# A change to a kernel

A Trainium2 kernel in Tile. Each change is traced through the code before it is run; then its result is given, and at the end why.

## The inputs

The reference program's inputs, by name, type and shape:

~~~text
x: float32 [4, 512, 512]
ctx_2048: float32 [4, 512, 512]
g_xattn: float32 [2]
g_ffn: float32 [2]
L0_xattn_w: float32 [512]
L0_xattn_u: float32 [512]
L0_ffn_w1: float32 [2048, 512]
L0_ffn_w2: float32 [2048, 512]
L0_ffn_w3: float32 [512, 2048]
L1_xattn_wq: float32 [512, 512]
L1_xattn_bq: float32 [512]
L1_xattn_wkv: float32 [1024, 512]
L1_xattn_bkv: float32 [1024]
L1_xattn_wp: float32 [512, 512]
L1_xattn_bp: float32 [512]
L1_ffn_gamma: float32 [512]
L1_ffn_W: float32 [512, 512]
~~~

## The kernel

This version passes the check below. Parts that the changes do not touch are left out, as marked.

~~~python
import math
from itertools import groupby
from contextlib import ExitStack
import concourse.bass as bass
import concourse.tile as tile
from concourse import mybir
from concourse.masks import make_identity
from concourse._compat import with_exitstack
F32 = mybir.dt.float32
F32R = mybir.dt.float32r
BF16 = mybir.dt.bfloat16
I8 = mybir.dt.int8
# ... lines 13 to 16 left out
PSUM = bass.MemoryType.PSUM
DRAM = bass.MemoryType.DRAM
P = 128
# ... lines 20 to 24 left out
def kernel_body(
    ctx: ExitStack,
# ... lines 27 to 42 left out
    gamma: bass.AP,
    wf: bass.AP,
    out: bass.AP,
):
    nc = tc.nc
    NB, T, D = x.shape
    FF = w1.shape[0]
    NT, NC, NF = T // P, D // P, FF // D
    NH, DH = 16, 32
    NP = NH // 2
    QSCALE = 1.0 / math.sqrt(DH)
    GS = 64
    ROWS = 3
    NG = D // GS
# ... lines 57 to 63 stand in the diff
    dr = ctx.enter_context(tc.tile_pool(name="scratch", bufs=1, space=DRAM))
    ident = cp.tile([P, P], F32, name="ident")
    make_identity(nc, ident)
    identb = cp.tile([P, P], BF16, name="identb")
    nc.vector.tensor_copy(identb, ident)
    ones = cp.tile([P, P], F32, name="ones")
    nc.gpsimd.memset(ones, 1.0)
    comb = cp.tile([P, 2, DH], F32, name="comb")
    for i in range(2):
        nc.vector.tensor_tensor(
            comb[:, i, :],
            ident[:, 2 * DH * i : 2 * DH * i + DH],
            ident[:, 2 * DH * i + DH : 2 * DH * (i + 1)],
            ALU.add,
# ... lines 78 to 91 left out
    gamma_b = cp.tile([P, D], F32, name="gamma_b")
    sq = cp.tile([P, NC], F32, name="sq")
    swp_b = cp.tile([P, D], F32, name="swp_b")
    coef = cp.tile([P, 4], F32, name="coef")
    wD = [[dr.tile([P, NC, D], F32, name=f"wD{m}_{f}") for f in range(NF)] for m in range(3)]
    cD = [dr.tile([P, NC, T], F32, name=f"cD{b}") for b in range(NB)]
    kD = [[dr.tile([2, P, T], F32, name=f"kD{b}_{g}") for g in range(NC)] for b in range(NB)]
    vD = [dr.tile([P, NT, D], F32, name=f"vD{b}") for b in range(NB)]
    qD = [[dr.tile([2, P, T], F32, name=f"qD{b}_{g}") for g in range(NC)] for b in range(NB)]
    def psum_tile(name, tag, dtype=F32):
        pool, bufs = psum["now"]
        return pool.tile([P, D], dtype, name=name, tag=tag, bufs=bufs[tag])
    def bank(name, dtype=F32):
        return psum_tile(name, "m", dtype)
# ... lines 106 to 114 left out
    def in_turn(ins):
        if "on" in turn:
            if "ahead" in turn:
                behind(ins, turn["ahead"])
            turn["last"] = ins
        return ins
    def next_turn():
        if "last" in turn:
            turn["ahead"] = turn["last"]
    def matmul(*args, **kwargs):
        return in_turn(nc.tensor.matmul(*args, **kwargs))
    def transpose(*args):
        return in_turn(nc.tensor.transpose(*args))
    def blocks(a):
        return a.rearrange("p (c q) -> p c q", q=P)
    def bcast(row):
        return row.unsqueeze(0).to_broadcast([P, row.shape[0]])
    def columns(row):
        return row.rearrange("(c p) -> p c", p=P)
    def rsqrt(v, n):
# ... lines 135 to 137 left out
        nc.vector.tensor_scalar(
            y.bitcast(I32), half, -1.0, float(0x5F3759DF), ALU.mult, ALU.add
        )
        for _ in range(3):
# ... lines 142 to 145 left out
            nc.vector.scalar_tensor_tensor(y2, t, 1.5, y, ALU.add, ALU.mult)
            y = y2
        return y
    def layernorm(xb, rms=False, tiles=range(NT), pinned=False):
        n = len(tiles)
        mv = sm.tile([P, n, 2], F32, name="mv", tag="mv")
        for i, t in enumerate(tiles):
# ... lines 153 to 158 left out
        if rms:
            nc.vector.tensor_scalar(v, mv[:, :, 1], LN_EPS, RMS_EPS, ALU.add, ALU.mult)
            nc.vector.tensor_tensor(v, v, mv[:, :, 1], ALU.add)
        else:
            nc.vector.tensor_scalar(v, mv[:, :, 1], LN_EPS, None, ALU.add)
        y = rsqrt(v, n)
        r = sm.tile([P, 2, n], F32, name="ln_r", tag="ln_r", bufs=6)
        nc.vector.tensor_copy(r[:, 0, :], y)
        nc.vector.scalar_tensor_tensor(r[:, 1, :], mv[:, :, 0], -1.0, y, ALU.mult, ALU.mult)
        return {t: (r[:, 0, i : i + 1], r[:, 1, i : i + 1]) for i, t in enumerate(tiles)}
    def centred(dst, xb, r, t):
        nc.scalar.activation(dst, xb[:, t, :], AF.Identity, bias=r[t][1], scale=r[t][0])
    def centred_aside(dst, xb, r, t):
        nc.gpsimd.tensor_scalar(dst, xb[:, t, :], r[t][0], r[t][1], ALU.mult, ALU.add)
    def absmax(dst, src):
        nc.vector.tensor_reduce(dst, src, AX.X, ALU.max, apply_absolute_value=True)
    def quantise(dst, src, rscale, lo, hi=127.0):
        nc.vector.tensor_scalar(src, src, rscale, hi, ALU.mult, ALU.min)
        nc.vector.tensor_scalar(src, src, lo, MAGIC, ALU.max, ALU.add)
        nc.vector.tensor_scalar(dst, src, MAGIC, None, ALU.subtract)
    def int8_scale(s, r, amax):
        nc.vector.tensor_scalar(s, amax, 1.0 / 127.0, 1e-8, ALU.mult, ALU.max)
        nc.vector.reciprocal(r, s)
    def rounded(src, r):
        nc.scalar.activation(src, src, AF.Identity, bias=magic[:, 0:1], scale=r)
    def transposed_rows(dst, src):
        pt = bank("qr_ps")
        for c in range(NC):
            transpose(pt[:, c * P : (c + 1) * P], src[:, c * P : (c + 1) * P], ident)
        nc.scalar.activation(dst, blocks(pt), AF.Identity, bias=magic[:, 1:2])
# ... lines 189 to 195 stand in the diff
                went = next(chain, None) is not None or went
                next_turn()
            if went:
                yield
    def split(half, src, bias):
        nc.scalar.activation(half[:, 0, :], src, AF.Identity, bias=bias)
        nc.vector.scalar_tensor_tensor(
            half[:, 1, :], src, bias, half[:, 0, :].bitcast(F32), ALU.add, ALU.subtract
        )
    def vectors():
        for i, g in enumerate((g_xattn, g_ffn)):
            nc.sync.dma_start(out=gates[:, 2 * i : 2 * i + 2], in_=bcast(g))
        nc.scalar.activation(gates, gates, AF.Tanh)
# ... lines 209 to 215 left out
    class Weights:
        def __init__(self, pool):
            self.pool = pool
            self.raw, self.sign, self.wT, self.ints = {}, {}, {}, {}
            self.asum = cp.tile([P, 3, NF, NC], F32, name="asum")
            self.sp = cp.tile([P, NC], F32, name="sp")
        def load(self, key, src):
            wn = self.pool.tile([P, NC, D], F32, name="wn", tag="wn", bufs=2)
            nc.sync.dma_start(out=wn, in_=src.rearrange("(j p) c -> p j c", p=P))
            self.raw[key] = wn
        def transposed(self, src, dst, alternate):
            for c in range(NC):
                pt = bank("wt_ps", BF16)
                for j in range(NC):
                    transpose(
                        pt[:, j * P : (j + 1) * P], src[:, j, c * P : (c + 1) * P], identb
                    )
                if (c + alternate) % 2:
                    nc.scalar.copy(dst(c), pt)
                else:
                    nc.vector.tensor_copy(dst(c), pt)
# ... lines 237 to 248 left out
        def signs(self, m, f, sums=True):
            sg = self.pool.tile([P, NC, D], BF16, name="sg", tag="sg", bufs=2)
# ... lines 251 to 256 left out
        def turned(self, m, f):
            wT = ring.tile([P, NC, D], F32R, name="wT", tag="w")
            self.transposed(self.sign.pop((m, f)), lambda c: wT[:, c, :], m + f)
            nc.sync.dma_start(out=wD[m][f], in_=wT.bitcast(F32))
            self.wT[m, f] = wT
# ... lines 262 to 267 left out
        def mean(self, m):
            s = sm.tile([P, 1], F32, name="asum1", tag="asum1")
            nc.vector.tensor_reduce(
                s, self.asum[:, m].rearrange("p f j -> p (f j)"), AX.X, ALU.add
            )
            return self.mean_abs(s, FF * D)
        def up_scales(self):
            nc.vector.tensor_scalar(coef[:, 0:1], self.mean(0), 0.5, None, ALU.mult)
            nc.vector.tensor_tensor(coef[:, 1:2], coef[:, 0:1], self.mean(1), ALU.mult)
        def down_scale(self):
            nc.vector.tensor_tensor(coef[:, 2:3], self.mean(2), gates[:, 2:3], ALU.mult)
        def rounded(self, key):
# ... lines 280 to 282 left out
            s = sq if key == "q" else self.sp
            r = sm.tile([P, NC], F32, name="w_r", tag="w_r")
            int8_scale(s, r, am)
            wi = self.pool.tile([P, NC, D], BF16, name="wi", tag="sg", bufs=2)
# ... lines 287 to 291 left out
        def ternary_sums(self):
            wn = self.raw["f"]
            part = sm.tile([P, GS], F32, name="w_part", tag="w_part", bufs=1)
            self.fsum = fsum = cp.tile([P, 1], F32, name="fsum")
            pieces = wn.rearrange("p j c -> p (j c)").rearrange("p (a c) -> p a c", a=GS)
            nc.vector.tensor_reduce(part, pieces, AX.X, ALU.add, apply_absolute_value=True)
            nc.vector.tensor_reduce(fsum, part, AX.X, ALU.add)
        def ternary(self):
            wn = self.raw.pop("f")
            mf = self.mean_abs(self.fsum, D * D)
            nc.vector.tensor_scalar(mf, mf, 1e-5, None, ALU.add)
            nc.vector.tensor_scalar(
                coef[:, 3:4], mf, gates[:, 3:4], 1.0 / 127.0, ALU.mult, ALU.mult
# ... lines 305 to 307 left out
            wi = self.pool.tile([P, NC, D], BF16, name="wi", tag="sg", bufs=2)
            for j in range(NC):
                quantise(wi[:, j, :], wn[:, j, :], rf, -1.0, 1.0)
            self.ints["f"] = wi
        def ints_turned(self, key):
            dst = {"q": wqT, "p": wpT, "f": wfT}[key]
            self.transposed(self.ints.pop(key), lambda c: dst[:, c, :], 0)
        def output_scales(self):
            pb = bank("pb_ps")
            for j in range(NC):
                full = self.pool.tile([P, P], F32, name="w_full", tag="w_full")
                nc.vector.tensor_copy(full, self.sp[:, j : j + 1].to_broadcast([P, P]))
                transpose(pb[:, j * P : (j + 1) * P], full, ident)
# ... lines 321 to 332 stand in the diff
        def transposed(self, dst, src):
            pt = bank("ct_ps")
            for c in range(NC):
                transpose(pt[:, c * P : (c + 1) * P], src[:, c * P : (c + 1) * P], ident)
            nc.scalar.copy(dst, blocks(pt))
        def fetch(self, b):
            if b < 2:
                cn = [
                    ff.tile([P, 2, D], F32, name="cn", tag=("xp", "hr")[b], bufs=3 - b)
                    for _ in range(2)
                ]
            else:
                whole = self.pool.tile([P, NC, D], F32, name="cn", tag="wn", bufs=2)
# ... lines 346 to 350 left out
        def load(self, b):
            if b == 1:
                cT = self.second
            else:
                cT = self.pool.tile([P, NC, T], F32, name=f"cT{b}", tag="cT")
            self.cT[b] = cT
            for t in range(NT):
# ... lines 358 to 361 left out
        def weights(self, i):
            wn = ring.tile([P, NC, D], F32, name="wkv_n", tag="w")
            half = wkv[i * D : (i + 1) * D, :]
            nc.sync.dma_start(out=wn, in_=half.rearrange("(j p) c -> p j c", p=P))
            self.raw.append(wn)
            if i:
                return
            with nc.allow_non_contiguous_dma(reason="a short vector, once"):
                nc.sync.dma_start(out=self.bkc, in_=columns(bkv[0:D]))
            nc.sync.dma_start(out=self.bv_b, in_=bcast(bkv[D : 2 * D]))
        def weights_turned(self, i):
            wn = self.raw[i]
            for j in range(NC):
                at = i * D + j * P
                self.transposed(self.wkvT[:, :, at : at + P], wn[:, j, :])
        def keys_values(self, b, tag):
            cT = self.cT[b]
            for g in range(NC):
                kp = psum_tile("k_ps", tag)
# ... lines 381 to 388 left out
                half = self.pool.tile([P, 2, T], F32R, name="k_half", tag="k_half", bufs=2)
                split(half, kp, self.bkc[:, g : g + 1])
                nc.sync.dma_start(
                    out=kD[b][g].rearrange("i p t -> p i t"), in_=half.bitcast(F32)
                )
                yield
            for t in range(NT):
                vp = psum_tile("v_ps", tag)
                for c in range(NC):
                    matmul(
                        vp,
                        lhsT=cT[:, c, t * P : (t + 1) * P],
                        rhs=self.wkvT[:, c, D : 2 * D],
# ... lines 402 to 408 stand in the diff
    def load_batch(b):
        xb = st.tile([P, NT, D], F32, name=f"xb{b}", tag="xb")
        rows = x[b].rearrange("(t p) d -> p t d", p=P)
        if b:
            nc.sync.dma_start(out=xb, in_=rows)
        else:
            for t in range(NT):
                nc.sync.dma_start(out=xb[:, t, :], in_=rows[:, t, :])
        return xb
    def wkv_layer(b, xb):
        kT = wk.tile([P, NC, T], F32, name=f"wk_k{b}", tag="wk_k")
# ... lines 420 to 423 left out
        for t in range(NT):
            xn = wk.tile([P, D], F32, name="wk_xn", tag="wk_v")
            centred(xn, xb, r, t)
            yield
            pt = bank("wk_ps")
            for c in range(NC):
                transpose(pt[:, c * P : (c + 1) * P], xn[:, c * P : (c + 1) * P], ident)
            nc.scalar.copy(kT[:, :, t * P : (t + 1) * P], blocks(pt))
        def chunk(c):
            def row(name):
                if b == 0 and c % 2:
                    return ff.tile([P, T + 1], F32, name=name, tag="ff_a", bufs=3)
                return wk.tile([P, T + 1], F32, name=name, tag=name)
            if b < 2:
                v = context.cT[b][:, c, :]
            else:
                v = wk.tile([P, T], F32, name="wk_v", tag="wk_v")
# ... lines 441 to 445 left out
            nc.vector.tensor_tensor_scan(
                o[:, 1:], w_c.to_broadcast([P, T]), k, NEG_INF, ALU.add, ALU.max
            )
            if b == 0:
                e = ring.tile([P, 4, T], F32, name="wk_e", tag="w")
            else:
                e = wk.tile([P, 4, T], F32, name="wk_e", tag="wk_e")
            z = row("wk_p")[:, 0:T]
            nc.gpsimd.tensor_tensor(z, k, o[:, 0:T], ALU.subtract)
            for i, (sign, at) in enumerate(((1.0, u_c), (-1.0, w_c), (-1.0, u_n), (1.0, w_n))):
                nc.scalar.activation(e[:, i, :], z, AF.Relu, bias=at, scale=sign)
            nc.scalar.activation(e, e, AF.Exp, scale=-1.0)
            yield True
            A, E2, E, A2 = (e[:, i, :] for i in range(4))
            q = row("wk_q")
            p = row("wk_p")
            nc.gpsimd.memset(q[:, 0:1], 0.0)
# ... lines 463 to 488 stand in the diff
        s = sm.tile([P, NG], F32, name="qg_s", tag="qg_s")
        absmax(s, grouped(src))
        nc.vector.tensor_scalar(s, s, 1e-5, 1.0 / 127.0, ALU.max, ALU.mult)
        r = sm.tile([P, NG], F32, name="qg_r", tag="qg_r")
        nc.vector.reciprocal(r, s)
        qi = ff.tile([P, D], I8, name="qg_i", tag="qg_i", bufs=1)
        nc.vector.tensor_tensor(
            grouped(qi), grouped(src), r.unsqueeze(2).to_broadcast([P, NG, GS]), ALU.mult
        )
        qb = ff.tile([P, D], BF16, name="qg_b", tag="qg_b", bufs=1)
# ... lines 499 to 503 left out
    def parts(src, tag, bufs, pool=None):
        pt = bank("tp_ps")
        for c in range(NC):
            transpose(pt[:, c * P : (c + 1) * P], src[:, c * P : (c + 1) * P], ident)
        part = (pool or ff).tile([P, 2, D], F32R, name=tag, tag=tag, bufs=bufs)
        nc.scalar.copy(part[:, 0, :], pt)
        nc.vector.tensor_tensor(
            part[:, 1, :], pt, part[:, 0, :].bitcast(F32), ALU.subtract
        )
        return part
    def ffn_layer(xb, made=None):
        r = layernorm(xb)
        xparts, wT, hparts, acc, hidden = {}, {}, {}, {}, {}
        size = NT if made else NT // 2
        def inputs(t):
            xn = ff.tile([P, D], F32, name="ff_xn", tag="ff_a", bufs=3)
            centred(xn, xb, r, t)
            hidden[t] = quantised(xn)
        def inputs_parts(t):
            last = t == 3 and made
            xparts[t] = parts(hidden.pop(t), "xp", 1 if last else 3, made.pool if last else None)
        def weights(m, f):
            if made:
                wT[m, f] = made.wT.pop((m, f))
            else:
                wT[m, f] = ring.tile([P, NC, D], F32R, name="wT", tag="w")
                nc.sync.dma_start(out=wT[m, f].bitcast(F32), in_=wD[m][f])
        def up(t, f, i):
            hp = psum_tile("ff_hp", "hp")
            part = xparts[t]
            for c in range(NC):
                for n in range(2):
                    matmul(
                        hp,
                        lhsT=part[:, n, c * P : (c + 1) * P],
                        rhs=wT[i, f][:, c, :],
                        start=(c == 0 and n == 0),
# ... lines 541 to 551 stand in the diff
        def down(t, f):
            if f == 0:
                acc[t] = psum_tile("ff_acc", "acc")
            part = hparts.pop((t, f))
            for c in range(NC):
                for n in range(2):
                    matmul(
                        acc[t],
                        lhsT=part[:, n, c * P : (c + 1) * P],
                        rhs=wT[2, f][:, c, :],
                        start=(f == 0 and c == 0 and n == 0),
                        stop=(f == NF - 1 and c == NC - 1 and n == 1),
                    )
            if f == NF - 1:
                xt = xb[:, t, :]
                nc.vector.scalar_tensor_tensor(
                    xt, acc.pop(t), coef[:, 2:3], xt, ALU.mult, ALU.add
                )
        units = [
            (size * k + i, f) for k in range(NT // size) for f in range(NF) for i in range(size)
        ]
        for t in range(size):
            if t == 3:
                inputs_parts(0)
                yield
            inputs(t)
            yield
        for t in range(1 if size > 3 else 0, size):
            inputs_parts(t)
# ... lines 581 to 616 stand in the diff
        alone = b == NB - 1
        if b not in whole:
            whole[b] = (
                pool.tile([P, NC, T], BF16, name="at_xqT", tag="at_xqT", bufs=1),
                pool.tile([P, T], F32, name="at_sxb", tag="at_sxb", bufs=1),
                pool.tile([P, NT, D], F32, name="at_o", tag="at_o", bufs=1),
            )
        xqT, sxb, o_all = whole[b]
        def row(name, dtype=F32):
            return pool.tile([P, D], dtype, name=name, tag="at_row", bufs=ROWS)
        def prepared(t, r):
# ... lines 628 to 633 stand in the diff
            full = row("at_full")[:, 0:P]
            nc.gpsimd.tensor_scalar(full, ones, s[:, 0:1], None, ALU.mult)
            yield True
            transposed_rows(xqT[:, :, t * P : (t + 1) * P], xn)
            sp = bank("sx_ps")[:, 0:P]
            transpose(sp, full, ident)
            nc.scalar.copy(sxb[:, t * P : (t + 1) * P], sp)
            nc.gpsimd.tensor_tensor(xb[:, t, :], xb[:, t, :], bp_b, ALU.add)
            yield True
        for t in tiles[::2]:
            r = layernorm(xb, tiles=range(t, t + 2))
            yield from in_steps([prepared(t, r), prepared(t + 1, r)], 1)
        qR, kR, V, PT, sums, made, lanes, out_s = {}, {}, {}, {}, {}, {}, {}, {}
        def rows(a):
            return slice(DH * a, DH * (a + 1))
        def project(g):
# ... lines 650 to 665 left out
            nc.vector.scalar_tensor_tensor(
                half[1], q, bias, half[0].bitcast(F32), ALU.add, ALU.subtract
# ... lines 668 to 670 left out
        def stack(dst, src, order):
            for a, i in enumerate(order):
# ... lines 673 to 678 left out
        def fetch_keys(p):
            kR[p] = pool.tile([P, 2, T], F32R, name="at_kR", tag="at_kR")
            stack(kR[p], kD[b][p // 2][:, pair(p), :], (0, 1, 0, 1))
        def fetch_queries(k):
            p, h = units[k]
            qR[k] = pool.tile([P, 2, 2 * P], F32R, name="at_qR", tag="at_qR", bufs=3)
            at = lo + 2 * P * h
            stack(qR[k], qD[b][p // 2][:, pair(p), at : at + 2 * P], (0, 0, 1, 1))
        def fetch_values(g):
            V[g] = pool.tile([P, NT, P], F32, name="at_V", tag="at_V")
            nc.sync.dma_start(out=V[g], in_=vD[b][:, :, g * P : (g + 1) * P])
        units = [(p, h) for p in range(NP) for h in range(len(tiles) // 2)]
        def scores(k, i, t):
            p, h = units[k]
# ... lines 693 to 699 stand in the diff
            nm = sm.tile([P, 1], F32, name="at_nm", tag="at_nm", bufs=8)
            nc.vector.tensor_reduce(nm, sp, AX.X, ALU.max, negate=True)
            lanes[k, i, t] = pool.tile([P, T], F32, name="at_P", tag="at_P", bufs=6)
            nc.scalar.activation(
                lanes[k, i, t],
                sp,
                AF.Exp,
                bias=nm,
                accum_out=sums[k][:, t, i : i + 1],
# ... lines 709 to 715 stand in the diff
                transpose(pt[:, m * P : (m + 1) * P], w[:, m * P : (m + 1) * P], ident)
            dst = PT[k][:, i, :, t * P : (t + 1) * P]
            if alone and i:
                made[k] = nc.vector.tensor_copy(dst, blocks(pt))
            else:
                made[k] = nc.scalar.copy(dst, blocks(pt))
        def values(k):
            p, h = units[k]
            acc = bank("o_ps")[:, 0 : 2 * P]
            for m in range(2):
                for i in range(2):
                    for a in range(2):
                        mm = matmul(
                            acc[rows(2 * i + a), :],
                            lhsT=V[p // 2][:, 2 * a + m, rows(2 * (p % 2) + i)],
                            rhs=PT[k][:, i, 2 * a + m, :],
                            start=(m == 0),
                            stop=(m == 1),
                        )
                        behind(mm, made[k])
            del PT[k]
            out_s[k] = pool.tile([P, 2 * P], F32, name="at_os", tag="at_os", bufs=1)
            nc.scalar.copy(out_s[k], acc)
        def collect(k):
            p, h = units[k]
            os = out_s.pop(k)
            pt = bank("ot_ps")[:, 0:P]
            for t in range(2):
                matmul(
                    pt[:, t * 64 : (t + 1) * 64],
                    lhsT=os[:, t * P : (t + 1) * P],
                    rhs=comb.rearrange("p i d -> p (i d)"),
                    start=True,
                    stop=True,
                )
            rt = sm.tile([P, 2, 2], F32, name="at_rt", tag="at_rt")
            nc.vector.reciprocal(rt, sums.pop(k))
            at = tiles[0] + 2 * h
            nc.vector.tensor_tensor(
                o_all[:, at : at + 2, p * 64 : p * 64 + 64].rearrange(
                    "p t (i d) -> p t i d", d=DH
                ),
                pt.rearrange("p (t i d) -> p t i d", i=2, d=DH),
                rt.unsqueeze(3).to_broadcast([P, 2, 2, DH]),
                ALU.mult,
            )
        project(0)
        fetch_keys(0)
        fetch_values(0)
        fetch_queries(0)
        yield
        project(1)
        fetch_queries(1)
# ... lines 769 to 799 stand in the diff
        def project_out(t):
            s = sm.tile([P, 2], F32, name="at_s", tag="at_s")
            o = o_all[:, t, :]
            absmax(s[:, 0:1], o)
            int8_scale(s[:, 0:1], s[:, 1:2], s[:, 0:1])
            rounded(o, s[:, 1:2])
            yield True
            oqT = pool.tile([P, NC, P], BF16, name="at_oqT", tag="at_oqT")
            transposed_rows(oqT, o)
            yield True
            pp = bank("p_ps")
            for c in range(NC):
                matmul(
                    pp, lhsT=oqT[:, c, :], rhs=wpT[:, c, :], start=(c == 0), stop=(c == NC - 1)
                )
            y = row("at_y")
            nc.vector.scalar_tensor_tensor(y, pp, s[:, 0:1], swp_b, ALU.mult, ALU.mult)
# ... lines 817 to 826 stand in the diff
        if r is None:
            r = layernorm(xb, rms=True, tiles=[t])
        xn = pool.tile([P, D], F32, name="tf_xn", tag="at_row", bufs=ROWS)
# ... lines 830 to 835 stand in the diff
        nc.vector.tensor_scalar(s[:, 1:2], s[:, 1:2], 127.0, None, ALU.mult)
        nc.vector.tensor_tensor(s[:, 2:3], s[:, 0:1], coef[:, 3:4], ALU.mult)
        rounded(xn, s[:, 1:2])
        yield True
        xT = pool.tile([P, NC, P], BF16, name="tf_xT", tag="at_oqT")
        transposed_rows(xT, xn)
        yield True
        fp = bank("f_ps")
        for c in range(NC):
            matmul(fp, lhsT=xT[:, c, :], rhs=wfT[:, c, :], start=(c == 0), stop=(c == NC - 1))
        xt = xb[:, t, :]
        nc.vector.scalar_tensor_tensor(xt, fp, s[:, 2:3], xt, ALU.mult, ALU.add)
        nc.sync.dma_start(out=out[b, t * P : (t + 1) * P, :], in_=xt)
        yield True
    def ternary_layer(b, xb, pool):
        r = layernorm(xb, rms=True)
        yield from in_steps([ternary(b, xb, pool, t, r) for t in range(NT)], 1)
    def next_batch(b):
        xs[b] = load_batch(b)
        yield
        yield from wkv_layer(b, xs[b])
    def late(make):
        yield from make()
    def place(line):
# ... lines 860 to 866 stand in the diff
        while lines:
            now = min(lines, key=place)
            if place(now) > until:
                return
            try:
                next(now["gen"])
                now["step"] += 1
                next_turn()
# ... lines 875 to 882 stand in the diff
        tc.tile_pool(name="boot_ps", bufs=1, space=PSUM) as boot_ps,
    ):
        psum["now"] = boot_ps, {"m": 2, "hp": 2, "acc": 4}
        context = Context(boot)
        made = Weights(boot)
        def event(place, *calls):
            def once():
                for call in calls:
                    call()
                yield
            line(once(), (place, place, 1))
        def at_us(us):
            return 0.3 * us / 88.0
        def at_unit(n):
            return 0.3 + 0.67 * n / 16.0
        xs[0] = load_batch(0)
        context.weights(0)
        context.fetch(0)
        vectors()
        context.weights(1)
        context.fetch(1)
# ... lines 904 to 910 stand in the diff
        event(at_us(34.0), lambda: context.weights_turned(1))
        event(at_us(53.0), lambda: context.load(1))
        line(
            context.keys_values(0, "acc"),
            (at_us(19.0), at_us(34.0), 4),
            (at_us(37.0), at_us(52.0), 4),
        )
        line(context.keys_values(1, "acc"), (at_us(55.0), at_us(87.0), 8))
        for k in range(2 * NF):
            f, m = divmod(k, 2)
            event(at_us(8.0 + 7.0 * k), lambda m=m, f=f: made.fetch(m, f))
            use = made.signs if f == 0 else made.magnitudes
# ... lines 923 to 929 stand in the diff
            (1, 1, 1.0, 2.2, 3.2),
            (2, 1, 1.6, 2.8, 3.6),
            (0, 2, 3.2, 4.2, 5.2),
            (1, 2, 5.0, 6.2, 7.2),
            (2, 2, 5.6, 6.8, 7.6),
            (0, 3, 7.2, 8.2, 9.2),
            (1, 3, 9.0, 10.2, 11.2),
            (2, 3, 9.6, 10.8, 11.6),
        ):
            event(at_unit(load), lambda m=m, f=f: made.fetch(m, f))
            event(at_unit(sign), lambda m=m, f=f: made.signs(m, f, m == 2))
            event(at_unit(end), lambda m=m, f=f: made.turned(m, f))
        event(at_unit(12.2), made.down_scale)
        for b, load, start in ((2, -0.7, 0.1), (3, 6.9, 8.3)):
            event(at_unit(load), lambda b=b: context.fetch(b))
            event(at_unit(start), lambda b=b: context.load(b))
            line(
                late(lambda b=b: context.keys_values(b, "m")),
                (at_unit(start + 0.2), at_unit(start + 7.4), 8),
            )
        for key, w, load in (("q", wq, 11.0), ("p", wp, 12.1), ("f", wf, 13.3)):
            event(at_unit(load), lambda key=key, w=w: made.load(key, w))
            if key == "f":
                event(at_unit(load + 0.8), made.ternary_sums)
                event(at_unit(load + 1.2), made.ternary)
            else:
                event(at_unit(load + 1.0), lambda key=key: made.rounded(key))
            event(at_unit(load + 2.0), lambda key=key: made.ints_turned(key))
        event(at_unit(14.7), made.output_scales)
        line(
# ... lines 960 to 973 stand in the diff
            early = (0.99, 1.0, 4) if b == 1 else (b - 0.19, b - 0.1, 3), (b - 0.08, b, 1)
# ... lines 975 to 995 stand in the diff
    "ctx_2048",
    "g_xattn",
    "g_ffn",
    "L0_xattn_w",
    "L0_xattn_u",
    "L0_ffn_w1",
    "L0_ffn_w2",
    "L0_ffn_w3",
    "L1_xattn_wq",
    "L1_xattn_bq",
# ... lines 1006 to 1012 left out
def kernel(**inputs):
    import numpy as _np
    import concourse.bacc as _bacc
    from concourse.bass_utils import run_bass_kernel_spmd as _run
    nc = _bacc.Bacc("TRN2", target_bir_lowering=False, num_devices=1)
    arrays, args = {}, []
    for name in _INS:
        a = _np.ascontiguousarray(inputs[name])
        arrays[f"in_{name}_dram"] = a
        args.append(
            nc.dram_tensor(
# ... lines 1024 to 1027 left out
    args.append(nc.dram_tensor("out_0_dram", shape, F32, kind="ExternalOutput").ap())
# ... lines 1029 to 1032 left out
~~~

## The check

Each version is built for the chip and then run in the instruction-level simulator with its race detector on. The run must end, and the outputs must be finite and agree with the reference within bounds. A version can fail by a data race, a semaphore race, a deadlock, NaN or inf, wrong values, a read of memory that it has not written, or a refusal by the build. The simulator fills memory that was never written with NaN and refuses most reads of bytes that still belong to an earlier tile. Tile gives a tile its slot at its first write; tiles of one tag take their slots in the order in which the code first writes them, while other ready work may be reordered; a deadlock over slots is found when the kernel is built.

## Change 1, to the kernel above

~~~diff
--- before.py
+++ after.py
@@ -57,7 +57,7 @@
     cp = ctx.enter_context(tc.tile_pool(name="const", bufs=1))
     st = ctx.enter_context(tc.tile_pool(name="state", bufs=4))
     sm = ctx.enter_context(tc.tile_pool(name="small", bufs=4))
-    ring = ctx.enter_context(tc.tile_pool(name="ring", bufs=4))
+    ring = ctx.enter_context(tc.tile_pool(name="ring", bufs=5))
     ff = ctx.enter_context(tc.tile_pool(name="ffn", bufs=2))
     wk = ctx.enter_context(tc.tile_pool(name="wkv", bufs=1))
     psum = {}
@@ -189,7 +189,7 @@
     def in_steps(chains, delay):
         ahead = []
         for j, chain in enumerate(chains):
-            ahead += [(k + delay * j, -j, chain) for k in range(6)]
+            ahead += [(k + delay * j, -j, chain) for k in range(8)]
         for _, group in groupby(sorted(ahead, key=lambda a: a[:2]), key=lambda a: a[0]):
             went = False
             for _, _, chain in group:
@@ -321,12 +321,11 @@
             nc.vector.tensor_scalar(swp_b, pb, gates[:, 1:2], None, ALU.mult)
             nc.sync.dma_start(out=bp_b, in_=bcast(bp))
             nc.vector.tensor_scalar(bp_b, bp_b, gates[:, 1:2], None, ALU.mult)
-            nc.sync.dma_start(out=gamma_b, in_=bcast(gamma))
     class Context:
         def __init__(self, pool):
             self.pool = pool
             self.bkc = pool.tile([P, NC], F32, name="bkc")
-            self.bv_b = pool.tile([P, D], F32, name="bv_b")
+            self.bv_b = gamma_b
             self.wkvT = pool.tile([P, NC, 2 * D], F32, name="wkvT")
             self.cT, self.cn, self.raw = {}, {}, []
             self.second = st.tile([P, NC, T], F32, name="cT1", tag="xb")
@@ -402,7 +401,7 @@
                         start=(c == 0),
                         stop=(c == NC - 1),
                     )
-                V = self.pool.tile([P, D], F32, name="V", tag="V", bufs=2)
+                V = self.pool.tile([P, D], F32, name="V", tag="k_half", bufs=2)
                 nc.vector.tensor_tensor(V, vp, self.bv_b, ALU.add)
                 nc.sync.dma_start(out=vD[b][:, t, :], in_=V)
                 yield
@@ -463,26 +462,29 @@
             nc.gpsimd.memset(p[:, 0:1], 0.0)
             nc.vector.tensor_tensor_scan(q[:, 1:], A2, E2, 0.0, ALU.mult, ALU.add)
             nc.gpsimd.tensor_tensor(E2, E2, v, ALU.mult)
+            den = q[:, 0:T]
+            nc.vector.tensor_tensor(den, A, den, ALU.mult)
+            yield True
             nc.vector.tensor_tensor_scan(p[:, 1:], A2, E2, 0.0, ALU.mult, ALU.add)
-            den = E2
-            nc.vector.tensor_tensor(den, A, q[:, 0:T], ALU.mult)
             nc.gpsimd.tensor_tensor(den, den, E, ALU.add)
+            nc.gpsimd.tensor_tensor(E, E, v, ALU.mult)
+            yield True
             for h in range(2):
                 half = den[:, h * (T // 2) : (h + 1) * (T // 2)]
                 nc.vector.reciprocal(half, half)
-            yield True
-            nc.gpsimd.tensor_tensor(E, E, v, ALU.mult)
             nc.gpsimd.tensor_tensor(A, A, p[:, 0:T], ALU.mult)
             nc.gpsimd.tensor_tensor(A, A, E, ALU.add)
-            nc.vector.tensor_tensor(den, A, den, ALU.mult)
+            yield True
+            y = E2
+            nc.vector.tensor_tensor(y, A, den, ALU.mult)
             yield True
             pt = bank("wy_ps")
             for t in range(NT):
-                transpose(pt[:, t * P : (t + 1) * P], den[:, t * P : (t + 1) * P], ident)
+                transpose(pt[:, t * P : (t + 1) * P], y[:, t * P : (t + 1) * P], ident)
             xc = xb[:, :, c * P : (c + 1) * P]
             nc.vector.scalar_tensor_tensor(xc, blocks(pt), gates[:, 0:1], xc, ALU.mult, ALU.add)
             yield True
-        yield from in_steps([chunk(c) for c in range(NC)], 4 if b else 2)
+        yield from in_steps([chunk(c) for c in range(NC)], 6 if b else 3)
     def grouped(a):
         return a.rearrange("p (g c) -> p g c", c=GS)
     def quantised(src):
@@ -541,11 +543,13 @@
                         stop=(c == NC - 1 and n == 1),
                     )
             return hp
-        def gate(t, f, hp):
+        def gate(hp):
             z = ff.tile([P, D], F32, name="ff_z", tag="ff_a", bufs=3)
-            nc.scalar.activation(z, hp[0], AF.Tanh, scale=coef[:, 0:1])
-            nc.vector.scalar_tensor_tensor(z, z, 1.0, hp[0], ALU.add, ALU.mult)
-            nc.vector.scalar_tensor_tensor(z, hp[1], coef[:, 1:2], z, ALU.mult, ALU.mult)
+            nc.scalar.activation(z, hp, AF.Tanh, scale=coef[:, 0:1])
+            nc.vector.scalar_tensor_tensor(z, z, 1.0, hp, ALU.add, ALU.mult)
+            return z
+        def gated(t, f, z, hp):
+            nc.vector.scalar_tensor_tensor(z, hp, coef[:, 1:2], z, ALU.mult, ALU.mult)
             hidden[t, f] = quantised(z)
         def gate_parts(t, f):
             hparts[t, f] = parts(hidden.pop((t, f)), "hr", 2)
@@ -581,36 +585,37 @@
             yield
         weights(0, 0)
         weights(1, 0)
-        for n, (t, f) in enumerate(units):
-            i = t % size
-            if i == min(1, size - 1):
-                weights(2, f)
-            after = units[n + 1] if n + 1 < len(units) else None
-            if after and after[1] != f:
-                weights(0, after[1])
-            hp = [up(t, f, 0)]
+        for n in range(len(units) + 2):
+            now = n < len(units)
+            if now:
+                t, f = units[n]
+                i = t % size
+                if i == min(1, size - 1):
+                    weights(2, f)
+                after = units[n + 1] if n + 1 < len(units) else None
+                if after and after[1] != f:
+                    weights(0, after[1])
+                z = gate(up(t, f, 0))
             yield
-            hp.append(up(t, f, 1))
-            if after and after[1] != f:
-                weights(1, after[1])
-            next_turn()
-            if n:
+            if now:
+                hp = up(t, f, 1)
+            if n > 1:
+                down(*units[n - 2])
+            if now:
+                if after and after[1] != f:
+                    weights(1, after[1])
+                gated(t, f, z, hp)
+            yield
+            if 0 < n <= len(units):
                 gate_parts(*units[n - 1])
-            gate(t, f, hp)
-            yield
-            if n:
-                down(*units[n - 1])
-            if size < NT:
+            if now and size < NT:
                 next_turn()
                 if (t, f) in ((0, 1), (1, 2)):
                     inputs(f + 1)
                 elif (t, f) in ((1, 1), (1, 3)):
                     inputs_parts(2 if f == 1 else 3)
-            yield
-        gate_parts(*units[-1])
-        yield
-        down(*units[-1])
-        yield
+            if n < len(units) + 1:
+                yield
     whole = {}
     def attention_layer(b, xb, pool, tiles=range(NT)):
         lo, n = tiles[0] * P, len(tiles) * P
@@ -628,6 +633,7 @@
             xn = row("at_xn")
             centred_aside(xn, xb, r, t)
             s = sm.tile([P, 2], F32, name="at_s", tag="at_s")
+            yield True
             absmax(s[:, 0:1], xn)
             int8_scale(s[:, 0:1], s[:, 1:2], s[:, 0:1])
             rounded(xn, s[:, 1:2])
@@ -693,7 +699,7 @@
             if k not in sums:
                 sums[k] = sm.tile([P, 2, 2], F32, name="at_sum", tag="at_sum")
             at = t * P
-            sp = psum_tile("s_ps", "hp" if alone else "m")
+            sp = psum_tile("s_ps", "hp")
             matmul(
                 sp, lhsT=qR[k][:, i, at : at + P], rhs=kR[p][:, i, :], start=True, stop=True
             )
@@ -709,7 +715,7 @@
             )
         def turned(k, i, t):
             if k not in PT:
-                PT[k] = pool.tile([P, 2, NT, 2 * P], F32, name="at_PT", tag="at_PT")
+                PT[k] = pool.tile([P, 2, NT, 2 * P], F32, name="at_PT", tag="at_PT", bufs=1)
             w = lanes.pop((k, i, t))
             pt = psum_tile("pt_ps", "acc" if alone else "m")
             for m in range(NT):
@@ -769,31 +775,37 @@
         yield
         for k in range(len(units) + 2):
             now, before = k < len(units), 0 < k <= len(units)
-            for t in range(2):
-                for stage in (0, 1) if t == 0 else (1, 0):
-                    for i in range(2):
-                        if stage == 0 and now:
-                            scores(k, i, t)
-                        if stage == 1 and before:
-                            turned(k - 1, i, t)
-                    next_turn()
-                if t == 0 and k > 1:
-                    collect(k - 2)
-                yield
-            if k > len(units):
-                break
-            if before:
-                values(k - 1)
+            for i in range(2):
+                if now:
+                    scores(k, i, 0)
+            next_turn()
+            if k > 1:
+                values(k - 2)
+            next_turn()
+            for i in range(2):
+                if before:
+                    turned(k - 1, i, 0)
+            next_turn()
+            for i in range(2):
+                if now:
+                    scores(k, i, 1)
+            yield
+            for i in range(2):
+                if before:
+                    turned(k - 1, i, 1)
+            next_turn()
+            if k > 1:
+                collect(k - 2)
             if now:
                 p, h = units[k]
                 if h == 0:
                     if p + 1 < NP:
                         fetch_keys(p + 1)
-                    if p % 2 and p // 2 + 1 < NC:
-                        fetch_values(p // 2 + 1)
                     if p % 2 == 0 and p // 2 + 2 < NC:
                         next_turn()
                         project(p // 2 + 2)
+                elif p % 2 and p // 2 + 1 < NC:
+                    fetch_values(p // 2 + 1)
                 if k + 2 < len(units):
                     fetch_queries(k + 2)
             yield
@@ -817,10 +829,9 @@
             (nc.vector if alone else nc.gpsimd).tensor_tensor(
                 xb[:, t, :], xb[:, t, :], y, ALU.add
             )
+            yield True
             if b == NB - 1:
                 yield from ternary(b, xb, pool, t, None)
-            else:
-                yield True
         yield from in_steps([project_out(t) for t in tiles], 1)
     def ternary(b, xb, pool, t, r):
         last = b == NB - 1
@@ -830,6 +841,8 @@
         (centred if last else centred_aside)(xn, xb, r, t)
         (nc.vector if last else nc.gpsimd).tensor_tensor(xn, xn, gamma_b, ALU.mult)
         s = sm.tile([P, 3], F32, name="tf_s", tag="tf_s")
+        if not last:
+            yield True
         absmax(s[:, 0:1], xn)
         nc.vector.tensor_scalar(s[:, 0:1], s[:, 0:1], 1e-5, None, ALU.add)
         nc.vector.reciprocal(s[:, 1:2], s[:, 0:1])
@@ -860,7 +873,8 @@
         k = line["step"]
         for start, end, steps in line["parts"]:
             if k < steps:
-                return start + (end - start) * k / steps
+                at = start + (end - start) * k / steps
+                return (math.floor(at * SLOTS) + 0.8) / SLOTS if line["aside"] else at
             k -= steps
         return end
     def run(until):
@@ -875,8 +889,9 @@
             except StopIteration:
                 lines.remove(now)
     lines = []
-    def line(gen, *parts):
-        lines.append({"gen": gen, "parts": parts, "step": 0})
+    SLOTS = NT * NF + 1
+    def line(gen, *parts, aside=False):
+        lines.append({"gen": gen, "parts": parts, "step": 0, "aside": aside})
     xs = {}
     with (
         tc.tile_pool(name="boot", bufs=1) as boot,
@@ -904,7 +919,7 @@
         line(
             wkv_layer(0, xs[0]),
             (at_us(3.0), at_us(16.0), 4),
-            (at_us(18.0), at_us(67.0), 10),
+            (at_us(18.0), at_us(69.0), 15),
         )
         event(at_us(5.0), lambda: context.weights_turned(0))
         event(at_us(17.0), lambda: context.load(0))
@@ -923,7 +938,7 @@
             event(at_us(18.0 + 7.0 * k), lambda m=m, f=f, use=use: use(m, f))
         for m, us in ((0, 46.0), (1, 58.0)):
             event(at_us(us), lambda m=m: made.turned(m, 0))
-        event(at_unit(0.15), made.up_scales)
+        event(at_unit(-0.05), made.up_scales)
         for m, f, load, sign, end in (
             (2, 0, -1.8, -0.8, -0.3),
             (0, 1, -0.65, 0.3, 1.2),
@@ -960,14 +975,17 @@
             late(lambda: ffn_layer(xs[0], made)),
             (at_us(65.0), at_us(86.0), 8),
             (at_unit(0), at_unit(16), 48),
-            (at_unit(16.1), at_unit(16.4), 2),
-        )
-        line(next_batch(1), (at_unit(0.5), at_unit(0.5), 1), (at_unit(1.3), at_unit(13.8), 21))
+            (at_unit(16), at_unit(16.4), 5),
+        )
+        line(next_batch(1), (at_unit(0.5), at_unit(0.5), 1), (at_unit(1.3), at_unit(13.8), 28))
         run(0.99)
-    line(next_batch(2), (1.0, 1.0, 1), (1.04, 1.8, 21))
-    line(next_batch(3), (2.0, 2.0, 1), (2.04, 2.8, 21))
+    nc.sync.dma_start(out=gamma_b, in_=bcast(gamma))
+    for b in (2, 3):
+        line(
+            next_batch(b), (b - 1.0, b - 1.0, 1), (b - 0.96, b - 0.2, 28), aside=True
+        )
     ps = ctx.enter_context(tc.tile_pool(name="ps", bufs=1, space=PSUM))
-    psum["now"] = ps, {"m": 4, "hp": 2, "acc": 2}
+    psum["now"] = ps, {"m": 3, "hp": 3, "acc": 2}
     at = ctx.enter_context(tc.tile_pool(name="att", bufs=2))
     for b in range(NB):
         if b:
@@ -975,21 +993,26 @@
             line(
                 late(lambda b=b: ffn_layer(xs[b])),
                 *((early[0],) if b == 1 else early),
-                (b, b + 1.0, 48),
-                (b + 1.01, b + 1.05, 2),
-            )
-        start = b + 1.0 + 3 / 16 + 1 / 96 - 0.02 * b
-        end = start + 0.95
+                (b, b + 16 / SLOTS, 48),
+                (b + 16 / SLOTS, b + 17.67 / SLOTS, 5),
+            )
+        start = b + 1 + 3.1 / SLOTS
+        end = start + 18 / SLOTS
         line(
             late(lambda b=b: attention_layer(b, xs[b], at)),
-            (b + 1.0 if b == 0 else b + 0.7, b + 1.03 if b == 0 else b + 0.9, 3),
-            (b + 1.06, b + 1.12, 3),
-            (b + 1.12, b + 1.13, 2),
-            (start, end, 53),
-            (end, end + 0.15, 6),
+            (b + 1.0 if b == 0 else b + 0.7, b + 1.03 if b == 0 else b + 0.9, 4),
+            (b + 1 + 0.75 / SLOTS, b + 1 + 2.0 / SLOTS, 4),
+            (b + 1 + 2.05 / SLOTS, b + 1 + 2.45 / SLOTS, 2),
+            (start, end, 36),
+            (end, end + 2.4 / SLOTS, 6),
+            (end + 2.4 / SLOTS, end + 3.4 / SLOTS, 4),
         )
         if b < NB - 1:
-            line(late(lambda b=b: ternary_layer(b, xs[b], at)), (end + 0.18, end + 0.35, 6))
+            line(
+                late(lambda b=b: ternary_layer(b, xs[b], at)),
+                (end + 3 / SLOTS, end + 8 / SLOTS, 7),
+                aside=True,
+            )
     run(NB + 9)
 _INS = [
     "x",
~~~

### Trace

1. Hunks in order.
- `ring` bufs 4→5: one more slot of tag "w".
- `in_steps`: 6→8 advances per chain.
- `gamma_b` load leaves `output_scales`; `self.bv_b` becomes `gamma_b`.
- `V` moves to tag "k_half".
- `chunk`: `den` in place in `q`, `y = E2`, two more yields, delays 6/3.
- `gate` split into `gate` and `gated`.
- FFN loop: `down` lags two units; tags "hp", "acc", "hr", "ff_a", "w".
- `prepared`: one more yield.
- `scores` always on "hp".
- `at_PT` bufs 2→1.
- Attention loop reordered; `fetch_values` moved to h=1.
- `project_out`, `ternary`: added yields.
- `place`, `line`, `SLOTS`, new step counts; `up_scales` earlier; gamma load after boot; PSUM m3, hp3, acc2.

2. SBUF. D=16×32=512, `bank` holds T columns, so T=512, NT=NC=4; the units give NF=4. A [P,4,512] fp32 tile is 8 KiB per partition. The ring grows 8 KiB. Boot loses `bv_b` (2 KiB) and tag V (2×2 KiB), a net +2 KiB there. `at_PT` is 2×4×256×4 = 8 KiB, so attention is net 0. Does boot still fit? Several allocations are left out and the total cannot be formed. PSUM: 3+3+2 = 8 banks.

3. `gamma_b`. `weights(0)` writes it from `bkv`; `keys_values` reads it only in boot lines, the last ending at at_unit(15.7)=0.957, below `run(0.99)`. The gamma load is traced afterwards, a tracked write after read, and before any `ternary`. `V` (2 KiB) fits the 4 KiB slot, and each is released by its own DMA.

4. `chunk`. Scan q reads A2, E2; E2 then becomes E2·v. `den = A*q[:,0:T]` overwrites q after the scan, and column 0 was memset. `den += E` precedes `E *= v`, both on GpSimd, dependency tracked. Scan p reads E2 before `y` overwrites it. The value is unchanged. Yields: five, plus any in lines 441–445, which are left out; 8 advances cover up to 8.
Delay 3 for b=0, counting five yields: chunk c runs steps 3c..3c+4. Odd chunks use "ff_a" (3 slots): o, z, q, p. z's readers precede q and p, and o is read only by z, so p takes a freed slot. Chunks 1 (3..7) and 3 (9..13) do not overlap; nor do 0 and 2 in `wk`. Delay 6: no overlap, so `wk_e` with one slot is free. The count 28 = 4 + 18+6 and 15 = 9+6 suggest six yields; chunk 1 then covers 3..8, still before 9.

5. `up_scales` at -0.05: 0.3−0.002=0.298. The last `magnitudes` of m = 0 and 1, which `up_scales` reads, is at at_us(67)=0.228, earlier. The first `gate` now comes in step 8 of the FFN line if eight yields precede it: inputs give 4+1 yields, parts 3, total 8. That step is placed at at_unit(0)=0.300, after 0.298. `coef[:,0:2]` is written before it is read.

6. FFN loop. Yields: 16×3+3+2 = 53 = 48+5. In trip n, `down(n-2)` pops `hparts` made in trip n−1. "hr" has 2 slots: `gate_parts(n-1)` is written after `down(n-2)`, so at most two are live. `hidden[n-1]` stays live while `gated(n)` writes `hidden[n]`, so in trace order two of the tiles that `quantised` returns are live. Before the change `gate_parts(n-1)` preceded `gate(n)`, and one slot could do. The returned tile is in lines 499–503, which are left out. `qb` has bufs=1; but `parts` transposes with fp32 `ident` into an fp32 bank, so the returned tile is not `qb`. For size 4, inputs 1,2,3 are all held before their parts, so three returned tiles coexist, matching "ff_a" with bufs=3.

7. "ff_a" count, supposing that tag or an in-place result. Trip n: hidden(n−1) and z(n) are live. If the result is a new tile, that makes three; if in place, two. With size 2, `inputs(2)` is called at the end of trip n=2 (t=0, f=1) after `gate_parts(1)`: live are hidden(2) and hidden[2] for the input. Trip 3: z(3) is the third. In place, this fits, and `gate_parts(2)` then `inputs_parts(2)` free two. With a new tile a fourth is live in trace order before `gate_parts(2)`, one more than the three slots; boot's `inputs(3)` with two held would likewise take xn plus result on top of two = 4, in the passing code too. So the result is likely in place or under another tag. In place, the peak within one FFN line is 3. `inputs(3)` at n=5 and its parts at n=7: trip 6 holds input, hidden(5), z(6) = 3; trip 7 likewise. In boot, the FFN inputs begin at 65 µs while chunk 3's last step is at 65.6: step at 65 and 67.6 take xn slots; chunk 3 has q, p already allocated (steps 10 of 15), released without the FFN. No cycle.

8. "acc" with 2 slots, size 2: acc[0], acc[1] end at down(6), down(7); acc[2] opens at down(8), afterwards. For the last batch, `turned` uses "acc": attention starts at 4.18, FFN 3 ends at 3+17.67/17=4.04. Key collision: `hidden[t]` against `(t,f)` differ. In boot "acc" has 4 slots; `keys_values(1)` ends by 0.297.

9. Ring. Size 2: weights(2,f) at odd n; W2(f−1) is last read by down(n−2) in the same trip n, later in trace. Live at trip 3: W0(1), W1(1), W2(0), W2(1), W0(2) = 5. W1(2) comes after `down(1)` and `up`, which free slots. Five fits. Boot, unit n step B at n+1/3: W2(0)'s last `down(3)` in trip 5 at 5.33. At 5.2 `turned(0,2)`: live W2(0), W0(1), W1(1), W2(1), plus new = 5. At 7.2: W2(0) free, W0(1) freed at 7.0. At 7.6: W2(1), W0(2), W1(2), new. At 9.2 four plus none over. At 3.6: W2(0), three of f=1. Post-boot early `weights(0,0)`, `(1,0)` in step 4 (3.. at place b): previous W2(3) only. Bounded by 5.

10. Attention. `at_PT` one slot: `values(k-2)` precedes `turned(k-1)`, which writes the next PT. `at_P` 6 slots: at trip k, four lanes of k−1 plus two new = 6; two turned, two added = 6; fits. `at_os`: values(k−2), collect(k−2) in the same trip. `fetch_values` for p=1,h=1 is k=3; first use p=2, k=4, at trip 6. It needs V[0]'s slot only at g=2 (k=7), V[0] finished at trip 5. `sums` live k−2..k = 3 of 4. Yields 18×2 = 36. "hp" shared with FFN: hp from `up` is consumed within the same step now, so no slot is held across a yield. "m" banks are also consumed in step.

11. Yields in `prepared` (3), `project_out`+`ternary` (4+3=7 ≤ 8), `ternary` (4). "at_row" 3 slots, `prepared`: xn0, xn1, full0 at step 1; full1 at step 2 follows chain order −j: chain 1 first, needing a fourth while xn0 and full0 are released by chain 0's transposes, traced later in the same step. Are they blocked? full1's write is on GpSimd; `transposed_rows` depends on none of it, and PE instructions only are turn-chained. Tile may reorder ready work, so the slot frees. Before the change the same count arose at step 1.
`ternary` b<3: xn live steps j..j+2, three at a time; chain j+3 opens before chain j... xn is released in advance 3 (step j+2), so fine.

12. Weighing. The steps above found no certain fault. Remaining risks: boot space (+2 KiB) and a slot cycle through unseen tags. The riskiest new access is the ring at five live tiles, closed by `bufs=5`. The forecast is a pass.

Verdict before the run: it passes the check (chance of passing: 57 in 100).

### Result

The version passed the check.

## Why change 1 passed

A near version read memory that it had not written, or went out of bounds:

~~~text
RuntimeError: Attempt to read data for sbuf tensor coef_103 (id: 24) accessed memory that's uninitialized
~~~

From that version to this one:

~~~diff
--- before.py
+++ after.py
@@ -939,5 +939,5 @@
         for m, us in ((0, 46.0), (1, 58.0)):
             event(at_us(us), lambda m=m: made.turned(m, 0))
-        event(at_unit(0.15), made.up_scales)
+        event(at_unit(-0.05), made.up_scales)
         for m, f, load, sign, end in (
             (2, 0, -1.8, -0.8, -0.3),
~~~

The tightest place is the first read of `coef[:, 0:1]`. The rule comes from the code: `run` always advances the line with the smallest `place`, so places fix trace order, and a read traced before its writer has no write to wait for.

Change 1 moved `z = gate(up(t, f, 0))` ahead of the loop's first `yield`. Eight yields precede it in boot (4+1 for inputs, 3 for parts), so it runs as step 8, at `at_unit(0)` = 0.300. In the starting kernel `gate` stood after that yield, in step 9 at 0.314, which kept it behind `up_scales` at `at_unit(0.15)` = 0.306.

`event(at_unit(-0.05), made.up_scales)` puts the write at 0.298: before 0.300, and after the last `magnitudes` of m = 0 and 1, which `up_scales` reads, at `at_us(67)` = 0.228.

The near version kept 0.15, so 0.300 came before 0.306. The message names `coef_103` as uninitialized but not the reader; outside `up_scales` itself, the only printed read of `coef` placed between 0.298 and 0.306 is `nc.scalar.activation(z, hp, AF.Tanh, scale=coef[:, 0:1])`. On a chip that read would likely take stale bytes as the scale (not run).

The trace in hindsight. The forecast was right. Step 5 decided it (0.298 before 0.300); step 12 ranked the ring riskiest instead.

False steps:
- Step 4, "Yields: five": six are printed, so chunk c runs 3c..3c+5; the step reached six later from the counts.
- Step 9, "At 9.2 four plus none over": five are live, W2(1) until 9.33, W0(2), W1(2), W2(2) and the new W0(3).
- Step 11, "4+3=7": `project_out` has three yields, so 3+3=6.

Steps 6 and 7 rested on left-out lines, inferring the tile that `quantised` returns from the passing code. The result settles boot space (+2 KiB) and the slot cycles, both build matters.

To carry over. When a change moves an instruction across a `yield` in a generator scheduled by place, recompute the place of its first run and compare it with the place of the event that first writes each operand it reads.
